# A change to a kernel

A Trainium2 kernel in Tile for eight cores. Each change is traced through the code before it is run; then its result is given, and at the end why.

## The inputs

From the reference program:

~~~python
kernel_name = 'mk_adaln_d1_jaxref_r4_0bc225'
~~~

The reference program's inputs, by name, type and shape, before any split over the cores:

~~~text
L0_attn_x: bfloat16 [8, 2048, 256]
L0_attn_w_qkv: bfloat16 [256, 1536]
L0_attn_b_qkv: bfloat16 [1536]
L0_attn_w_fc: bfloat16 [512, 256]
L0_attn_b_fc: bfloat16 [256]
L0_attn_gamma: bfloat16 [256]
L0_attn_beta: bfloat16 [256]
L0_ffn_W_r: bfloat16 [256, 256]
L0_ffn_W_k: bfloat16 [256, 256]
L0_ffn_W_v: bfloat16 [256, 256]
L0_ffn_mu_r: bfloat16 [256]
L0_ffn_mu_k: bfloat16 [256]
L0_c: bfloat16 [8, 256]
L0_wmod: bfloat16 [256, 1536]
~~~

## The kernel

This version passes the check below.

~~~python
import concourse.bass as bass
from concourse import mybir
from concourse.libnrt import PhysicalAddress, get_dma_mask_from_physical, logical_to_physical_core_id
BF = mybir.dt.bfloat16
F32 = mybir.dt.float32
A = mybir.ActivationFunctionType
O = mybir.AluOpType
AX = mybir.AxisListType
ET = mybir.EngineType
ALL = ("core_a", "core_b", "hbm")
NP = 8
NARM = 512
DL = 0.25
def input_shard_spec():
    return {"L0_attn_x": (ALL, None, None), "L0_c": (ALL, None)}
def kernel(tc, ins, outs):
    nc = tc.nc
    V, S, G, PE = nc.vector, nc.scalar, nc.gpsimd, nc.tensor
    out = outs[0]
    x = ins["L0_attn_x"]
    xv = x[0].rearrange("(b j p) d -> b p j d", p=128, j=2)
    xq = x[0].rearrange("(q j p) d -> q p j d", p=128, j=4)
    ov = out.rearrange("b (u j p) d -> u p b j d", p=128, j=2)
    with tc.sbuf_pool(name="cst", bufs=1) as cst, tc.sbuf_pool(name="wk", bufs=3) as wk, \
            tc.sbuf_pool(name="wk6", bufs=6) as wk6, \
            tc.psum_pool(name="ps", bufs=1) as ps:
        def C(shape, dt, name):
            return cst.tile(shape, dt, name=name)
        def P(shape, dt, name, tag, bufs):
            return ps.tile(shape, dt, name=name, tag=tag, bufs=bufs)
        X = [C([128, 4, 256], BF, f"X{q}") for q in range(4)]
        XH = [C([128, 2, 258], BF, f"XH{b}") for b in range(8)]
        XB = [C([128, 2, 256], BF, f"XB{b}") for b in range(8)]
        XT = [C([128, 2, 512], BF, f"XT{q}") for q in range(4)]
        H = [C([128, 2, 2 + 256], BF, f"H{u}") for u in range(NP)]
        every = [C([128, 7, 2, 256], BF, f"ev{u}") for u in range(NP)]
        mine = [C([128, 2, 256], BF, f"mine{u}") for u in range(NP)]
        row = lambda n: ins[n].rearrange("(o n) -> o n", o=1)
        nc.sync.dma_start(out=X[0][:, 0:2], in_=xv[0])
        nc.sync.dma_start(out=X[0][:, 2:4], in_=xv[1])
        for q in range(1, 4):
            nc.sync.dma_start(out=X[q][:], in_=xq[q])
        crow = C([1, 256], BF, "crow")
        S.dma_start(out=crow[:], in_=ins["L0_c"][:, :])
        brow = C([1, 1536], BF, "brow")
        S.dma_start(out=brow[:], in_=row("L0_attn_b_qkv"))
        bfc = C([1, 256], BF, "bfc")
        S.dma_start(out=bfc[:], in_=row("L0_attn_b_fc"))
        wm = ins["L0_wmod"].rearrange("(k p) n -> p k n", p=128)
        wmA = C([128, 2, 512], BF, "wmA")
        nc.sync.dma_start(out=wmA[:], in_=wm[:, :, 0:512])
        wqkv = C([128, 2, 1536], BF, "wqkv")
        nc.sync.dma_start(out=wqkv[:], in_=ins["L0_attn_w_qkv"].rearrange("(k p) n -> p k n", p=128))
        wmB = C([128, 2, 1024], BF, "wmB")
        nc.sync.dma_start(out=wmB[:], in_=wm[:, :, 512:1536])
        wfc = C([128, 4, 256], BF, "wfc")
        nc.sync.dma_start(out=wfc[:], in_=ins["L0_attn_w_fc"].rearrange("(k p) n -> p k n", p=128))
        gbb = C([128, 2, 256], BF, "gbb")
        for i, n in enumerate(("L0_attn_gamma", "L0_attn_beta")):
            nc.sync.dma_start(out=gbb[:, i, :], in_=row(n).broadcast_to([128, 256]))
        mu_rows = C([1, 2, 256], BF, "mu_rows")
        nc.sync.dma_start(out=mu_rows[:, 0, :], in_=row("L0_ffn_mu_r"))
        nc.sync.dma_start(out=mu_rows[:, 1, :], in_=row("L0_ffn_mu_k"))
        wf = []
        for n in ("W_r", "W_k", "W_v"):
            t = C([128, 2, 256], BF, n)
            nc.sync.dma_start(out=t[:], in_=ins[f"L0_ffn_{n}"].rearrange("(k p) n -> p k n", p=128))
            wf.append(t)
        man = tc.manual_schedule(engines={ET.PE, ET.Activation, ET.DVE, ET.Pool})
        man.__enter__()
        ones = C([128, 512], BF, "ones")
        V.memset(ones[:], 1.0)
        hcol = C([128, 4], BF, "hcol")
        V.memset(hcol[:, 0:1], 0.5)
        V.memset(hcol[:, 1:2], -1.0 / 256)
        V.memset(hcol[:, 2:3], 1.0 / (256 * DL))
        mhalf = C([128, 2], F32, "mhalf")
        V.memset(mhalf[:], -0.5)
        for b in range(8):
            V.memset(XH[b][:, :, 256:258], 1.0)
        V.memset(H[0][:, :, 0:2], 0.0)
        ident = C([128, 128], BF, "ident")
        G.memset(ident[:], 0.0)
        G.affine_select(out=ident[:], in_=ident[:], pattern=[[-1, 128]], compare_op=O.not_equal,
                        fill=1.0, base=0, channel_multiplier=1)
        bqb, bkb = C([33, 512], BF, "bqb"), C([33, 512], BF, "bkb")
        G.memset(bqb[:], 0.0)
        G.memset(bkb[:], 0.0)
        ab = C([128, 4, 128], BF, "ab")
        V.memset(ab[:], 0.0)
        jrow = C([128, 2], F32, "jrow")
        S.activation(jrow[:], mhalf[:], A.Tanh)
        def fill(n, tag="pt"):
            w = P([128, 512], F32, "fill", tag, 2)
            for _ in range(n):
                PE.matmul(w[:], ones[:, 0:128], ones[:], start=True, stop=True)
        gp = [P([128, 512], F32, f"g{k}", "pa", 2) for k in range(2)]
        sts = [C([128, 2, 6], F32, f"st{b}") for b in range(8)]
        mvs = [C([128, 2, 2], F32, f"mv{b}") for b in range(8)]
        ves = [C([128, 2], F32, f"ve{b}") for b in range(8)]
        nms = [C([128, 2], F32, f"nm{b}") for b in range(8)]
        rss = [C([128, 2], F32, f"rs{b}") for b in range(8)]
        nbs = [C([128, 2], F32, f"nb{b}") for b in range(8)]
        def xt(t):
            return X[t // 4][:, t % 4, :]
        def bn(t):
            V.bn_stats(sts[t // 2][:, t % 2, :], xt(t))
        def ag(b):
            for j in range(2):
                V.bn_aggr(mvs[b][:, j, :], sts[b][:, j, :])
        def vn(b):
            V.tensor_scalar(ves[b][:], mvs[b][:, :, 1], 1e-5, None, O.add)
            V.tensor_scalar(nms[b][:], mvs[b][:, :, 0], -1.0, None, O.mult)
            G.tensor_tensor(rss[b][:], ves[b][:], mhalf[:], O.pow)
            if b != 6:
                G.tensor_tensor(nbs[b][:], nms[b][:], rss[b][:], O.mult)
        def apply_act(t):
            b, j = t // 2, t % 2
            S.activation(XH[b][:, j, 0:256], xt(t), A.Identity, bias=nbs[b][:, j:j + 1], scale=rss[b][:, j:j + 1])
        def apply_dve(t):
            b, j = t // 2, t % 2
            V.tensor_scalar(XH[b][:, j, 0:256], xt(t), mvs[b][:, j, 0:1], rss[b][:, j:j + 1], O.subtract, O.mult)
        def gram(t):
            b, j = t // 2, t % 2
            for k in range(2):
                PE.matmul(gp[k][:, k * 128:257], XH[b][:, j, k * 128:(k + 1) * 128], XH[b][:, j, k * 128:257], start=t == 0, stop=t == 15)
        def xtr(q, tag="pt"):
            r = []
            for k in range(2):
                tp = P([128, 512], BF, "tpx", tag, 2)
                for j in range(4):
                    PE.transpose(tp[:, j * 128:(j + 1) * 128], XH[2 * q + j // 2][:, j % 2, k * 128:(k + 1) * 128], ident[:])
                r.append(tp)
            return r
        def xev(q, r, eng):
            for k in range(2):
                if eng[k] == "a":
                    S.activation(XT[q][:, k, :], r[k][:], A.Copy, bias=DL)
                else:
                    V.tensor_scalar(XT[q][:, k, :], r[k][:], DL, None, O.add)
        fill(9)
        ccol = P([128, 2], F32, "ccol", "pv", 1)
        for k in range(2):
            PE.matmul(ccol[:, k:k + 1], crow[:, k * 128:(k + 1) * 128], hcol[0:1, 0:1], start=True, stop=True)
        fill(1)
        th = C([128, 2], F32, "thc")
        sl = C([128, 2], F32, "sl")
        shl = C([128, 2, 4], BF, "shl")
        mc = C([128, 4], F32, "mc")
        ca1 = C([128, 2], F32, "ca1")
        sahl = C([128, 2, 4], BF, "sahl")
        S.activation(th[:], ccol[:], A.Tanh)
        bn(0)
        bn(1)
        ag(0)
        bn(2)
        vn(0)
        bn(3)
        ag(1)
        apply_act(0)
        apply_act(1)
        bn(4)
        vn(1)
        bn(5)
        V.scalar_tensor_tensor(sl[:], th[:], 1.0, ccol[:], O.add, O.mult)
        ag(2)
        V.tensor_copy(shl[:, :, 0], sl[:])
        bn(6)
        V.tensor_tensor(shl[:, :, 1], sl[:], shl[:, :, 0], O.subtract)
        V.tensor_scalar(shl[:, :, 2], shl[:, :, 0], -DL, None, O.mult)
        vn(2)
        bn(7)
        ag(3)
        for t in range(2, 6):
            apply_act(t)
        gram(0)
        fill(1)
        gram(1)
        fill(1)
        gram(2)
        fill(1)
        gram(3)
        mcp = P([128, 4, 2], F32, "mcp", "pv", 1)
        for a in range(4):
            for k in range(2):
                PE.matmul(mcp[:, a, :], wmA[:, k, a * 128:(a + 1) * 128], shl[:, k, 0:2], start=k == 0, stop=k == 1)
        bn(8)
        vn(3)
        bn(9)
        ag(4)
        V.tensor_reduce(mc[:], mcp[:], AX.X, O.add)
        bn(10)
        vn(4)
        V.tensor_scalar(ca1[:], mc[:, 2:4], 1.0, None, O.add)
        V.tensor_copy(sahl[:, :, 0], mc[:, 0:2])
        bn(11)
        ag(5)
        V.tensor_tensor(sahl[:, :, 1], mc[:, 0:2], sahl[:, :, 0], O.subtract)
        V.scalar_tensor_tensor(sahl[:, :, 2], ca1[:], -DL, mc[:, 0:2], O.mult, O.add)
        V.tensor_scalar(sahl[:, :, 2], sahl[:, :, 2], 1.0 / (256 * DL), None, O.mult)
        bn(12)
        vn(5)
        bn(13)
        ag(6)
        wkp, wqd, wvd = C([128, 2, 512], BF, "wkp"), C([128, 2, 512], BF, "wqd"), C([128, 2, 512], BF, "wvd")
        def wscale(dst, off, k):
            V.tensor_scalar(dst[:, k, :], wqkv[:, k, off:off + 512], ca1[:, k:k + 1], None, O.mult)
        bn(14)
        vn(6)
        bn(15)
        ag(7)
        vn(7)
        wscale(wkp, 512, 0)
        wscale(wkp, 512, 1)
        apply_dve(12)
        apply_dve(13)
        wscale(wqd, 0, 0)
        wscale(wqd, 0, 1)
        apply_dve(15)
        wscale(wvd, 1024, 0)
        wscale(wvd, 1024, 1)
        for t in range(6, 12):
            apply_act(t)
        apply_act(14)
        bqf, bkf = C([1, 512], F32, "bqf"), C([1, 512], F32, "bkf")
        bps = [P([128, 512], F32, nm, "pk", 2) for nm in ("bq", "bk")]
        gz = P([128, 2, 256], F32, "gz", "pr", 1)
        work = []
        for w, off in ((0, 0), (1, 512)):
            work.append(lambda w=w, off=off: PE.matmul(bps[w][:], ones[0:1, 0:128], brow[:, off:off + 512], start=True, stop=False))
            for k in range(2):
                for h in range(2):
                    work.append(lambda w=w, off=off, k=k, h=h: PE.matmul(bps[w][:], sahl[:, k, h:h + 1].broadcast_to([128, 128]),
                                                                        wqkv[:, k, off:off + 512], start=False, stop=k == 1 and h == 1))
        for i, o in ((0, 0), (1, 768)):
            for n in range(4):
                k, h = n // 2, n % 2
                work.append(lambda i=i, o=o, n=n, k=k, h=h: PE.matmul(gz[:, i, :], shl[:, k, h:h + 1].broadcast_to([128, 128]),
                                                                     wmB[:, k, o:o + 256], start=n == 0, stop=n == 3))
        for t in range(4, 16):
            gram(t)
            if t < 8:
                fill(1)
            elif t < 13:
                for _ in range(2):
                    work.pop(0)()
            elif t == 13:
                while work:
                    work.pop(0)()
        S.activation(bqb[32:33, :], bps[0][32:33, :], A.Copy)
        fill(2)
        gabs, gsg = C([128, 2, 256], F32, "gabs"), C([128, 2, 256], F32, "gsg")
        g2 = C([128, 2, 256], F32, "g2")
        gs = C([128, 2, 258], BF, "gs")
        wfm = C([128, 4], F32, "wfm")
        jk4 = C([128, 256], BF, "jk4")
        wfcc = C([128, 4, 256], BF, "wfcc")
        for p in range(3):
            V.tensor_scalar(jk4[:], wfc[:, p, :], 1.0 / 256, 0.0, O.mult, O.add, accum_out=wfm[:, p:p + 1])
        S.activation(bqf[:], bps[0][0:1, :], A.Copy)
        V.tensor_copy(gs[:, 0, 0:257], gp[0][:, 0:257])
        S.activation(gs[:, 1, 128:257], gp[1][:, 128:257], A.Copy)
        S.activation(gabs[:, 0, :], gz[:, 0, :], A.Abs, scale=2.0)
        tb = P([128, 128], BF, "tb", "pt", 2)
        PE.transpose(tb[:], gs[:, 0, 128:256], ident[:])
        V.tensor_copy(gs[:, 1, 0:128], tb[:])
        V.tensor_scalar(gsg[:], gz[:], 0.0, 0.5, O.is_ge, O.subtract)
        tsb = C([128, 2, 512], BF, "tsb")
        tz = {}
        for m in (1, 0):
            t = tz[m] = P([128, 512], F32, "tz", "pt", 2)
            for k in range(2):
                PE.matmul(t[:], gs[:, k, m * 128:(m + 1) * 128], wkp[:, k, :], start=k == 0, stop=k == 1)
        rws = []
        for w in (wqd, wkp):
            rw = P([128, 512], F32, "rw", "pa", 2)
            for k in range(2):
                PE.matmul(rw[:], gs[:, k, 256:257].broadcast_to([128, 128]), w[:, k, :], start=k == 0, stop=k == 1)
            rws.append(rw)
        S.activation(tsb[:, 1, :], tz[1][:], A.Copy)
        V.tensor_copy(tsb[:, 0, :], tz[0][:])
        S.activation(bkb[0:1, :], bps[1][0:1, :], A.Copy)
        V.tensor_copy(bqb[0:1, :], rws[0][0:1, :])
        S.activation(bkb[32:33, :], rws[1][32:33, :], A.Copy)
        S.activation(bkf[:], bps[1][0:1, :], A.Copy, scale=2048.0)
        V.scalar_tensor_tensor(g2[:, 0, :], gabs[:, 0, :], 0.5, gsg[:, 0, :], O.max, O.mult)
        V.tensor_scalar(jk4[:], wfc[:, 3, :], 1.0 / 256, 0.0, O.mult, O.add, accum_out=wfm[:, 3:4])
        for p in range(4):
            V.tensor_scalar(wfcc[:, p, :], wfc[:, p, :], wfm[:, p:p + 1], None, O.subtract)
        S.activation(gabs[:, 1, :], gz[:, 1, :], A.Abs, scale=2.0)
        gg, gbeta = C([128, 256], BF, "gg"), C([128, 256], BF, "gbeta")
        G.tensor_tensor(gbeta[:], gbb[:, 1, :], g2[:, 0, :], O.mult)
        G.tensor_tensor(gg[:], gbb[:, 0, :], g2[:, 0, :], O.mult)
        def xb(b):
            for j in range(2):
                G.tensor_tensor(XB[b][:, j, :], xt(2 * b + j), gbeta[:], O.add)
        for b in range(4):
            xb(b)
        bvp = P([128, 4], F32, "bvp", "pr", 1)
        for p in range(4):
            c = slice(1024 + p * 128, 1024 + (p + 1) * 128)
            PE.matmul(bvp[:, p:p + 1], brow[:, c], hcol[0:1, 2:3], start=True, stop=False)
            for k in range(2):
                PE.matmul(bvp[:, p:p + 1], wqkv[:, k, c], sahl[:, k, 2:3], start=False, stop=k == 1)
        scp = P([128, 4, 64], F32, "scp", "pv", 1)
        hs = [(p, h, slice(p * 128 + h * 64, p * 128 + h * 64 + 64), scp[h * 64:h * 64 + 64, p, :]) for p in range(4) for h in range(2)]
        for p, h, c, o in hs:
            for k in range(2):
                PE.matmul(o, wqd[:, k, c], tsb[:, k, c], start=p == 0 and k == 0, stop=False)
        for p, h, c, o in hs:
            PE.matmul(o, bqb[:, c], bkb[:, c], start=False, stop=False)
        for p, h, c, o in hs:
            PE.matmul(o, bqf[:, c], bkf[:, c], start=False, stop=p == 3)
        tv = []
        for h2 in range(2):
            t = P([128, 2, 256], BF, "tv", "pt", 2)
            for i in range(2):
                p = 2 * h2 + i
                for k in range(2):
                    PE.transpose(t[:, i, k * 128:(k + 1) * 128], wvd[:, k, p * 128:(p + 1) * 128], ident[:])
            tv.append(t)
        rr = P([128, 256], F32, "rr", "pa", 2)
        PE.matmul(rr[:], ones[0:1, 0:128], bfc[:], start=True, stop=False)
        for k in range(2):
            PE.matmul(rr[:], shl[:, k, 0:1].broadcast_to([128, 128]), wmA[:, k, 0:256], start=False, stop=False)
            PE.matmul(rr[:], shl[:, k, 2:3].broadcast_to([128, 128]), wmA[:, k, 256:512], start=False, stop=k == 1)
        r0 = xtr(0, "pk")
        mup = P([128, 8], F32, "mup", "pr", 1)
        for a in range(2):
            for k in range(2):
                PE.matmul(mup[:, 2 * a + k:2 * a + k + 1], mu_rows[:, a, k * 128:(k + 1) * 128], ones[0:1, 0:1], start=True, stop=True)
        fill(4, "pa")
        mq = C([128, 4], F32, "mq")
        cb1 = C([128, 2], F32, "cb1")
        mu, mu1 = C([128, 4], F32, "mu"), C([128, 4], F32, "mu1")
        wrc, wrp = C([128, 2, 256], BF, "wrc"), C([128, 2, 256], BF, "wrp")
        wkc, wkpv = C([128, 2, 256], BF, "wkc"), C([128, 2, 256], BF, "wkpv")
        wvf = C([128, 2, 256], BF, "wvf")
        def ffn_t(a):
            t = P([128, 2, 256], BF, "tpf", "pt", 2)
            for k in range(2):
                for m in range(2):
                    PE.transpose(t[:, k, m * 128:(m + 1) * 128], wf[a][:, m, k * 128:(k + 1) * 128], ident[:])
            return t
        mx, ex = C([128, 4], F32, "mx"), C([128, 4, 64], F32, "ex")
        sm, rec = C([128, 4], F32, "sm"), C([128, 4], F32, "rec")
        V.tensor_reduce(mx[:], scp[:], AX.X, O.max)
        V.tensor_tensor(ex[:], scp[:], mx[:].unsqueeze(2).broadcast_to([128, 4, 64]), O.subtract)
        S.activation(ex[:], ex[:], A.Exp, scale=0.125)
        bvs = C([128, 4], F32, "bvs")
        V.tensor_copy(bvs[:], bvp[:])
        wvt = C([128, 4, 256], BF, "wvt")
        V.tensor_scalar(wvt[:, 0, :], tv[0][:, 0, :], bvs[:, 0:1], None, O.add)
        for p in (2, 3):
            S.activation(wvt[:, p, :], tv[1][:, p - 2, :], A.Identity, bias=bvs[:, p:p + 1])
        V.tensor_reduce(sm[:], ex[:], AX.X, O.add)
        V.reciprocal(rec[:], sm[:])
        for h in range(2):
            r = slice(h * 64, h * 64 + 64)
            V.tensor_tensor(ab[r, :, r], ex[r], rec[r].unsqueeze(2).broadcast_to([64, 4, 64]), O.mult)
        V.tensor_scalar(wvt[:, 1, :], tv[0][:, 1, :], bvs[:, 1:2], None, O.add)
        rsum, rneg = C([128, 1], F32, "rsum"), C([128, 2], F32, "rneg")
        rrs = C([128, 256], F32, "rrs")
        S.activation(rrs[:], rr[:], A.Copy, scale=1.0 / (256 * DL), accum_out=rsum[:])
        xev(0, r0, "aa")
        dic = C([128, 2, 256], F32, "dic")
        vts = C([128, 4, 256], BF, "vts")
        vps = []
        for h2 in range(2):
            vp = P([128, 2, 256], F32, "vp", "pk", 2)
            for i in range(2):
                PE.matmul(vp[:, i, :], ab[:, 2 * h2 + i, :], wvt[:, 2 * h2 + i, :], start=True, stop=True)
            vps.append(vp)
        V.tensor_scalar(rneg[:], ca1[:], rsum[:], -1.0 / 256, O.add, O.mult)
        V.tensor_copy(vts[:, 0:2, :], vps[0][:])
        S.activation(vts[:, 2:4, :], vps[1][:], A.Copy)
        for k in range(2):
            V.tensor_scalar(dic[:, k, :], rrs[:], rneg[:, k:k + 1], None, O.add)
        for k in range(2):
            V.scalar_tensor_tensor(dic[:, k, k * 128:(k + 1) * 128], ident[:], ca1[:, k:k + 1],
                                   dic[:, k, k * 128:(k + 1) * 128], O.mult, O.add)
        V.tensor_copy(mu[:], mup[:, 0:4])
        V.tensor_scalar(mu1[:], mup[:, 0:4], -1.0, 1.0, O.mult, O.add)
        tk = ffn_t(1)
        tr_ = ffn_t(0)
        for k in range(2):
            S.activation(wkc[:, k, :], tk[:, k, :], A.Copy, scale=mu[:, 2 + k:3 + k])
        for k in range(2):
            S.activation(wrc[:, k, :], tr_[:, k, :], A.Copy, scale=mu[:, k:k + 1])
        msb = C([128, 2, 256], BF, "msb")
        mps = []
        for k in range(2):
            mp = P([128, 256], F32, "mp", "pk", 2)
            for p in range(4):
                PE.matmul(mp[:], vts[:, p, k * 128:(k + 1) * 128], wfcc[:, p, :], start=p == 0, stop=p == 3)
            mps.append(mp)
        mcq = P([128, 4, 2], F32, "mcq", "pv", 1)
        for a in range(4):
            for k in range(2):
                PE.matmul(mcq[:, a, :], wmB[:, k, 256 + a * 128:256 + (a + 1) * 128], shl[:, k, 0:2], start=k == 0, stop=k == 1)
        fill(1, "pa")
        for k in range(2):
            V.tensor_tensor(msb[:, k, :], mps[k][:], dic[:, k, :], O.add)
        V.tensor_reduce(mq[:], mcq[:], AX.X, O.add)
        sb_c = mq[:, 0:2]
        for k in range(2):
            V.tensor_scalar(wkpv[:, k, :], tk[:, k, :], mu1[:, 2 + k:3 + k], None, O.mult)
        V.tensor_scalar(cb1[:], mq[:, 2:4], 1.0, None, O.add)
        for k in range(2):
            V.tensor_scalar(wrp[:, k, :], tr_[:, k, :], mu1[:, k:k + 1], None, O.mult)
        V.scalar_tensor_tensor(g2[:, 1, :], gabs[:, 1, :], 0.5, gsg[:, 1, :], O.max, O.mult)
        def ffn_v():
            t = ffn_t(2)
            for k in range(2):
                V.scalar_tensor_tensor(wvf[:, k, :], t[:, k, :], 0.5, g2[:, 1, :], O.mult, O.mult)
        x1s, pks, prs, kas, ths, pys, r1s, mv2s, r2s = {}, {}, {}, {}, {}, {}, {}, {}, {}
        def stA_pe(u):
            q, j0 = u // 2, 2 * (u % 2)
            py = pys[u] = P([128, 2, 256], F32, "py", "pa", 2)
            for i in range(2):
                for k in range(2):
                    PE.matmul(py[:, i, :], XT[q][:, k, (j0 + i) * 128:(j0 + i + 1) * 128], msb[:, k, :], start=k == 0, stop=k == 1)
        def stA(u):
            ss = wk.tile([128, 2], F32, name="ss")
            jk = wk.tile([128, 256], BF, name="jk")
            for i in range(2):
                S.activation(jk[:], pys[u][:, i, :], A.Square, scale=1.0 / 16, accum_out=ss[:, i:i + 1])
            return ss
        def stA_eps(u, ss):
            v1 = wk.tile([128, 2], F32, name="v1")
            r1 = r1s[u] = wk.tile([128, 2], F32, name="r1")
            V.tensor_scalar(v1[:], ss[:], 1e-6, None, O.add)
            G.tensor_tensor(r1[:], v1[:], mhalf[:], O.pow)
        def stB(u):
            py, r1 = pys.pop(u), r1s.pop(u)
            t1 = wk.tile([128, 2, 256], BF, name="t1")
            for i in range(2):
                V.scalar_tensor_tensor(t1[:, i, :], py[:, i, :], r1[:, i:i + 1], gg[:], O.mult, O.mult)
            x1 = x1s[u] = wk6.tile([128, 2, 256], BF, name="x1")
            V.tensor_tensor(x1[:], t1[:], XB[u][:], O.add)
            st = wk.tile([128, 2, 6], F32, name="st2")
            mv = mv2s[u] = wk.tile([128, 2, 2], F32, name="mv2")
            for i in range(2):
                V.bn_stats(st[:, i, :], x1[:, i, :])
            for i in range(2):
                V.bn_aggr(mv[:, i, :], st[:, i, :])
            v2 = wk.tile([128, 2], F32, name="v2")
            r2 = r2s[u] = wk.tile([128, 2], F32, name="r2")
            nm = wk.tile([128, 1], F32, name="nm2")
            nb = wk.tile([128, 1], F32, name="nb2")
            V.tensor_scalar(v2[:], mv[:, :, 1], 1e-5, None, O.add)
            V.tensor_scalar(nm[:], mv[:, 1, 0:1], -1.0, None, O.mult)
            G.tensor_tensor(r2[:], v2[:], mhalf[:], O.pow)
            G.tensor_tensor(nb[:], nm[:], r2[:, 1:2], O.mult)
            return nb
        n2s, pts = {}, {}
        def stC_n2(u, nb):
            n2 = n2s[u] = wk.tile([128, 2, 256], BF, name="n2")
            mv, r2, x1 = mv2s.pop(u), r2s.pop(u), x1s[u]
            V.tensor_scalar(n2[:, 0, :], x1[:, 0, :], mv[:, 0, 0:1], r2[:, 0:1], O.subtract, O.mult)
            S.activation(n2[:, 1, :], x1[:, 1, :], A.Identity, bias=nb[:], scale=r2[:, 1:2])
        def stC_tr(u):
            n2 = n2s.pop(u)
            pt = P([128, 2, 256], BF, "pth", "pt", 2)
            for i in range(2):
                for k in range(2):
                    PE.transpose(pt[:, k, i * 128:(i + 1) * 128], n2[:, i, k * 128:(k + 1) * 128], ident[:])
            for k in range(2):
                S.activation(H[u][:, k, 2:258], pt[:, k, :], A.Identity, bias=sb_c[:, k:k + 1], scale=cb1[:, k:k + 1])
            if u + 1 < NP:
                G.tensor_copy(H[u + 1][:, :, 1:2], H[u][:, :, 257:258])
        def stD_k(u):
            pk = P([128, 2, 256], F32, "pk", "pk", 2)
            for d in range(2):
                n = 0
                for k in range(2):
                    for w, sh in ((wkpv, 1), (wkc, 0)):
                        PE.matmul(pk[:, d, :], w[:, k, d * 128:(d + 1) * 128], H[u][:, k, 2 - sh:258 - sh], start=n == 0, stop=n == 3)
                        n += 1
            kr = wk.tile([128, 2, 256], BF, name="kr")
            S.activation(kr[:], pk[:], A.Relu)
            return kr
        def stD_sq(u, kr):
            ka = kas[u] = wk.tile([128, 2, 256], BF, name="ka")
            G.tensor_tensor(ka[:], kr[:], kr[:], O.mult)
        def stD_r(u):
            pr = P([128, 2, 256], F32, "pr", "pr", 1)
            for i in range(2):
                n = 0
                for k in range(2):
                    for w, sh in ((wrp, 1), (wrc, 0)):
                        a = 2 + i * 128 - sh
                        PE.matmul(pr[:, i, :], H[u][:, k, a:a + 128], w[:, k, :], start=n == 0, stop=n == 3)
                        n += 1
            th = ths[u] = wk.tile([128, 2, 256], BF, name="th")
            S.activation(th[:], pr[:], A.Tanh, scale=0.5)
        def stE_pe(u):
            ka = kas.pop(u)
            pv = P([128, 2, 256], F32, "pv", "pv", 1)
            for i in range(2):
                for k in range(2):
                    PE.matmul(pv[:, i, :], ka[:, k, i * 128:(i + 1) * 128], wvf[:, k, :], start=k == 0, stop=k == 1)
            return pv
        def stE(u, pv):
            pd = wk.tile([128, 2, 256], BF, name="pd")
            V.scalar_tensor_tensor(pd[:], ths.pop(u)[:], 1.0, pv[:], O.add, O.mult)
            V.tensor_tensor(mine[u][:], pd[:], x1s.pop(u)[:], O.add)
        with tc.collective(replica_groups=[list(range(8))], shared_outs=[t[:] for t in every], sems=NP,
                           alternate_barrier_sems=True) as cc:
            def send(u):
                for arm in tc.SwitchCoreId([ET.Pool, ET.SP], n=NARM):
                    r = arm.logical % 8
                    if r == 0:
                        cc.wait_entry_barrier(synchronizes=[every[u][:]])
                        cc.wait_inc(cc.sems[u], 3 * 16 + 4 * 8, acquire=[every[u][:]])
                        nc.sync.dma_start(out=ov[u][:, 0], in_=mine[u][:])
                        for i in range(2):
                            nc.sync.dma_start(out=ov[u][:, 1:8, i], in_=every[u][:, :, i])
                    else:
                        root = logical_to_physical_core_id(arm.logical - r, arm.node_id_4, trn_type="TRN2")
                        pa = PhysicalAddress.from_phys(root, node_id=arm.node_id_4)
                        mask = get_dma_mask_from_physical(arm.pa.phys, root)
                        cc.remote_dma(every[u][:, r - 1], mine[u][:], remote_sem=cc.sems[u], pid=pa.pnc,
                                      routing_id=pa.rid, dma_engine_mask=mask)
            for i in range(NP + 3):
                a, b, d, e = i, i - 1, i - 2, i - 3
                if a < NP:
                    stA_pe(a)
                    ss = stA(a)
                if 0 <= b < NP:
                    nb = stB(b)
                if a < NP:
                    stA_eps(a, ss)
                if e >= 0:
                    pv = stE_pe(e)
                if 0 <= d < NP:
                    kr = stD_k(d)
                    stD_sq(d, kr)
                    stD_r(d)
                if e >= 0:
                    stE(e, pv)
                if 0 <= b < NP:
                    stC_n2(b, nb)
                    stC_tr(b)
                if i < 3:
                    r = xtr(i + 1)
                    xev(i + 1, r, "aa")
                if i == 0:
                    ffn_v()
                if i + 4 < NP:
                    xb(i + 4)
                if e >= 0:
                    send(e)
        man.__exit__(None, None, None)
~~~

## The check

Each version is built for the chip and then run in the instruction-level simulator with its race detector on. The run must end, and the outputs must be finite and agree with the reference within bounds. A version can fail by a data race, a semaphore race, a deadlock, NaN or inf, wrong values, a read of memory that it has not written, or a refusal by the build. The simulator fills memory that was never written with NaN and refuses most reads of bytes that still belong to an earlier tile. Tile gives a tile its slot at its first write; tiles of one tag take their slots in the order in which the code first writes them, while other ready work may be reordered; a deadlock over slots is found when the kernel is built.

## Change 1, to the kernel above

~~~diff
--- before.py
+++ after.py
@@ -49,10 +49,10 @@
         wm = ins["L0_wmod"].rearrange("(k p) n -> p k n", p=128)
         wmA = C([128, 2, 512], BF, "wmA")
         nc.sync.dma_start(out=wmA[:], in_=wm[:, :, 0:512])
+        wmB = C([128, 2, 1024], BF, "wmB")
+        nc.sync.dma_start(out=wmB[:], in_=wm[:, :, 512:1536])
         wqkv = C([128, 2, 1536], BF, "wqkv")
         nc.sync.dma_start(out=wqkv[:], in_=ins["L0_attn_w_qkv"].rearrange("(k p) n -> p k n", p=128))
-        wmB = C([128, 2, 1024], BF, "wmB")
-        nc.sync.dma_start(out=wmB[:], in_=wm[:, :, 512:1536])
         wfc = C([128, 4, 256], BF, "wfc")
         nc.sync.dma_start(out=wfc[:], in_=ins["L0_attn_w_fc"].rearrange("(k p) n -> p k n", p=128))
         gbb = C([128, 2, 256], BF, "gbb")
@@ -173,13 +173,18 @@
         ag(3)
         for t in range(2, 6):
             apply_act(t)
+        bqf, bkf = C([1, 512], F32, "bqf"), C([1, 512], F32, "bkf")
+        bps = [P([128, 512], F32, nm, "pk", 2) for nm in ("bq", "bk")]
+        gz = P([128, 2, 256], F32, "gz", "pr", 1)
         gram(0)
         fill(1)
         gram(1)
         fill(1)
         gram(2)
         fill(1)
+        PE.matmul(bps[0][:], ones[0:1, 0:128], brow[:, 0:512], start=True, stop=False)
         gram(3)
+        PE.matmul(bps[1][:], ones[0:1, 0:128], brow[:, 512:1024], start=True, stop=False)
         mcp = P([128, 4, 2], F32, "mcp", "pv", 1)
         for a in range(4):
             for k in range(2):
@@ -210,61 +215,60 @@
         bn(15)
         ag(7)
         vn(7)
+        gabs, gsg = C([128, 2, 256], F32, "gabs"), C([128, 2, 256], F32, "gsg")
+        g2 = C([128, 2, 256], F32, "g2")
+        wfm = C([128, 4], F32, "wfm")
+        jk4 = C([128, 256], BF, "jk4")
+        wfcc = C([128, 4, 256], BF, "wfcc")
+        def wmean(p):
+            V.tensor_scalar(jk4[:], wfc[:, p, :], 1.0 / 256, 0.0, O.mult, O.add, accum_out=wfm[:, p:p + 1])
+        def gate(i):
+            V.tensor_scalar(gsg[:, i, :], gz[:, i, :], 0.0, 0.5, O.is_ge, O.subtract)
+            V.scalar_tensor_tensor(g2[:, i, :], gabs[:, i, :], 0.5, gsg[:, i, :], O.max, O.mult)
         wscale(wkp, 512, 0)
-        wscale(wkp, 512, 1)
         apply_dve(12)
         apply_dve(13)
-        wscale(wqd, 0, 0)
-        wscale(wqd, 0, 1)
+        wscale(wkp, 512, 1)
         apply_dve(15)
-        wscale(wvd, 1024, 0)
-        wscale(wvd, 1024, 1)
-        for t in range(6, 12):
-            apply_act(t)
-        apply_act(14)
-        bqf, bkf = C([1, 512], F32, "bqf"), C([1, 512], F32, "bkf")
-        bps = [P([128, 512], F32, nm, "pk", 2) for nm in ("bq", "bk")]
-        gz = P([128, 2, 256], F32, "gz", "pr", 1)
         work = []
-        for w, off in ((0, 0), (1, 512)):
-            work.append(lambda w=w, off=off: PE.matmul(bps[w][:], ones[0:1, 0:128], brow[:, off:off + 512], start=True, stop=False))
-            for k in range(2):
-                for h in range(2):
-                    work.append(lambda w=w, off=off, k=k, h=h: PE.matmul(bps[w][:], sahl[:, k, h:h + 1].broadcast_to([128, 128]),
-                                                                        wqkv[:, k, off:off + 512], start=False, stop=k == 1 and h == 1))
         for i, o in ((0, 0), (1, 768)):
             for n in range(4):
                 k, h = n // 2, n % 2
                 work.append(lambda i=i, o=o, n=n, k=k, h=h: PE.matmul(gz[:, i, :], shl[:, k, h:h + 1].broadcast_to([128, 128]),
                                                                      wmB[:, k, o:o + 256], start=n == 0, stop=n == 3))
-        for t in range(4, 16):
+        for w, off in ((0, 0), (1, 512)):
+            for k in range(2):
+                for h in range(2):
+                    work.append(lambda w=w, off=off, k=k, h=h: PE.matmul(bps[w][:], sahl[:, k, h:h + 1].broadcast_to([128, 128]),
+                                                                        wqkv[:, k, off:off + 512], start=False, stop=k == 1 and h == 1))
+        for t in range(4, 8):
+            if t > 5:
+                apply_act(t)
             gram(t)
-            if t < 8:
-                fill(1)
-            elif t < 13:
-                for _ in range(2):
-                    work.pop(0)()
-            elif t == 13:
-                while work:
-                    work.pop(0)()
+            for _ in range(2):
+                work.pop(0)()
+        for t in range(8, 12):
+            apply_act(t)
+        S.activation(gabs[:], gz[:], A.Abs, scale=2.0)
+        apply_act(14)
+        gate(0)
+        for t in range(8, 16):
+            gram(t)
+            work.pop(0)()
         S.activation(bqb[32:33, :], bps[0][32:33, :], A.Copy)
-        fill(2)
-        gabs, gsg = C([128, 2, 256], F32, "gabs"), C([128, 2, 256], F32, "gsg")
-        g2 = C([128, 2, 256], F32, "g2")
+        fill(1)
         gs = C([128, 2, 258], BF, "gs")
-        wfm = C([128, 4], F32, "wfm")
-        jk4 = C([128, 256], BF, "jk4")
-        wfcc = C([128, 4, 256], BF, "wfcc")
-        for p in range(3):
-            V.tensor_scalar(jk4[:], wfc[:, p, :], 1.0 / 256, 0.0, O.mult, O.add, accum_out=wfm[:, p:p + 1])
-        S.activation(bqf[:], bps[0][0:1, :], A.Copy)
         V.tensor_copy(gs[:, 0, 0:257], gp[0][:, 0:257])
         S.activation(gs[:, 1, 128:257], gp[1][:, 128:257], A.Copy)
-        S.activation(gabs[:, 0, :], gz[:, 0, :], A.Abs, scale=2.0)
+        S.activation(bkb[0:1, :], bps[1][0:1, :], A.Copy)
         tb = P([128, 128], BF, "tb", "pt", 2)
         PE.transpose(tb[:], gs[:, 0, 128:256], ident[:])
+        wmean(0)
         V.tensor_copy(gs[:, 1, 0:128], tb[:])
-        V.tensor_scalar(gsg[:], gz[:], 0.0, 0.5, O.is_ge, O.subtract)
+        wscale(wqd, 0, 0)
+        wscale(wqd, 0, 1)
+        wmean(1)
+        gate(1)
         tsb = C([128, 2, 512], BF, "tsb")
         tz = {}
         for m in (1, 0):
@@ -279,29 +283,34 @@
             rws.append(rw)
         S.activation(tsb[:, 1, :], tz[1][:], A.Copy)
         V.tensor_copy(tsb[:, 0, :], tz[0][:])
-        S.activation(bkb[0:1, :], bps[1][0:1, :], A.Copy)
+        S.activation(bqf[:], bps[0][0:1, :], A.Copy)
         V.tensor_copy(bqb[0:1, :], rws[0][0:1, :])
         S.activation(bkb[32:33, :], rws[1][32:33, :], A.Copy)
         S.activation(bkf[:], bps[1][0:1, :], A.Copy, scale=2048.0)
-        V.scalar_tensor_tensor(g2[:, 0, :], gabs[:, 0, :], 0.5, gsg[:, 0, :], O.max, O.mult)
-        V.tensor_scalar(jk4[:], wfc[:, 3, :], 1.0 / 256, 0.0, O.mult, O.add, accum_out=wfm[:, 3:4])
-        for p in range(4):
-            V.tensor_scalar(wfcc[:, p, :], wfc[:, p, :], wfm[:, p:p + 1], None, O.subtract)
-        S.activation(gabs[:, 1, :], gz[:, 1, :], A.Abs, scale=2.0)
+        wscale(wvd, 1024, 0)
+        wscale(wvd, 1024, 1)
+        wmean(2)
+        wmean(3)
         gg, gbeta = C([128, 256], BF, "gg"), C([128, 256], BF, "gbeta")
         G.tensor_tensor(gbeta[:], gbb[:, 1, :], g2[:, 0, :], O.mult)
         G.tensor_tensor(gg[:], gbb[:, 0, :], g2[:, 0, :], O.mult)
         def xb(b):
             for j in range(2):
                 G.tensor_tensor(XB[b][:, j, :], xt(2 * b + j), gbeta[:], O.add)
-        for b in range(4):
-            xb(b)
-        bvp = P([128, 4], F32, "bvp", "pr", 1)
+        xb(0)
+        xb(1)
+        for p in range(4):
+            G.tensor_scalar(wfcc[:, p, :], wfc[:, p, :], wfm[:, p:p + 1], None, O.subtract)
+        xb(2)
+        xb(3)
+        bvp = P([128, 512], F32, "bvp", "pr", 1)
         for p in range(4):
             c = slice(1024 + p * 128, 1024 + (p + 1) * 128)
             PE.matmul(bvp[:, p:p + 1], brow[:, c], hcol[0:1, 2:3], start=True, stop=False)
             for k in range(2):
                 PE.matmul(bvp[:, p:p + 1], wqkv[:, k, c], sahl[:, k, 2:3], start=False, stop=k == 1)
+        for _ in range(5):
+            PE.matmul(bvp[:, 256:512], ones[:, 0:128], ones[:, 0:256], start=True, stop=True)
         scp = P([128, 4, 64], F32, "scp", "pv", 1)
         hs = [(p, h, slice(p * 128 + h * 64, p * 128 + h * 64 + 64), scp[h * 64:h * 64 + 64, p, :]) for p in range(4) for h in range(2)]
         for p, h, c, o in hs:
@@ -329,7 +338,7 @@
         for a in range(2):
             for k in range(2):
                 PE.matmul(mup[:, 2 * a + k:2 * a + k + 1], mu_rows[:, a, k * 128:(k + 1) * 128], ones[0:1, 0:1], start=True, stop=True)
-        fill(4, "pa")
+        fill(1, "pa")
         mq = C([128, 4], F32, "mq")
         cb1 = C([128, 2], F32, "cb1")
         mu, mu1 = C([128, 4], F32, "mu"), C([128, 4], F32, "mu1")
@@ -348,7 +357,7 @@
         V.tensor_tensor(ex[:], scp[:], mx[:].unsqueeze(2).broadcast_to([128, 4, 64]), O.subtract)
         S.activation(ex[:], ex[:], A.Exp, scale=0.125)
         bvs = C([128, 4], F32, "bvs")
-        V.tensor_copy(bvs[:], bvp[:])
+        V.tensor_copy(bvs[:], bvp[:, 0:4])
         wvt = C([128, 4, 256], BF, "wvt")
         V.tensor_scalar(wvt[:, 0, :], tv[0][:, 0, :], bvs[:, 0:1], None, O.add)
         for p in (2, 3):
@@ -372,21 +381,15 @@
                 PE.matmul(vp[:, i, :], ab[:, 2 * h2 + i, :], wvt[:, 2 * h2 + i, :], start=True, stop=True)
             vps.append(vp)
         V.tensor_scalar(rneg[:], ca1[:], rsum[:], -1.0 / 256, O.add, O.mult)
+        V.tensor_scalar(dic[:, 0, :], rrs[:], rneg[:, 0:1], None, O.add)
         V.tensor_copy(vts[:, 0:2, :], vps[0][:])
         S.activation(vts[:, 2:4, :], vps[1][:], A.Copy)
-        for k in range(2):
-            V.tensor_scalar(dic[:, k, :], rrs[:], rneg[:, k:k + 1], None, O.add)
+        V.tensor_scalar(dic[:, 1, :], rrs[:], rneg[:, 1:2], None, O.add)
         for k in range(2):
             V.scalar_tensor_tensor(dic[:, k, k * 128:(k + 1) * 128], ident[:], ca1[:, k:k + 1],
                                    dic[:, k, k * 128:(k + 1) * 128], O.mult, O.add)
-        V.tensor_copy(mu[:], mup[:, 0:4])
-        V.tensor_scalar(mu1[:], mup[:, 0:4], -1.0, 1.0, O.mult, O.add)
         tk = ffn_t(1)
         tr_ = ffn_t(0)
-        for k in range(2):
-            S.activation(wkc[:, k, :], tk[:, k, :], A.Copy, scale=mu[:, 2 + k:3 + k])
-        for k in range(2):
-            S.activation(wrc[:, k, :], tr_[:, k, :], A.Copy, scale=mu[:, k:k + 1])
         msb = C([128, 2, 256], BF, "msb")
         mps = []
         for k in range(2):
@@ -401,6 +404,12 @@
         fill(1, "pa")
         for k in range(2):
             V.tensor_tensor(msb[:, k, :], mps[k][:], dic[:, k, :], O.add)
+        V.tensor_copy(mu[:], mup[:, 0:4])
+        V.tensor_scalar(mu1[:], mup[:, 0:4], -1.0, 1.0, O.mult, O.add)
+        for k in range(2):
+            S.activation(wkc[:, k, :], tk[:, k, :], A.Copy, scale=mu[:, 2 + k:3 + k])
+        for k in range(2):
+            S.activation(wrc[:, k, :], tr_[:, k, :], A.Copy, scale=mu[:, k:k + 1])
         V.tensor_reduce(mq[:], mcq[:], AX.X, O.add)
         sb_c = mq[:, 0:2]
         for k in range(2):
@@ -408,103 +417,111 @@
         V.tensor_scalar(cb1[:], mq[:, 2:4], 1.0, None, O.add)
         for k in range(2):
             V.tensor_scalar(wrp[:, k, :], tr_[:, k, :], mu1[:, k:k + 1], None, O.mult)
-        V.scalar_tensor_tensor(g2[:, 1, :], gabs[:, 1, :], 0.5, gsg[:, 1, :], O.max, O.mult)
         def ffn_v():
             t = ffn_t(2)
             for k in range(2):
                 V.scalar_tensor_tensor(wvf[:, k, :], t[:, k, :], 0.5, g2[:, 1, :], O.mult, O.mult)
-        x1s, pks, prs, kas, ths, pys, r1s, mv2s, r2s = {}, {}, {}, {}, {}, {}, {}, {}, {}
+        x1s, pks, prs, kas, ths, pys, r1s, mv2s, r2s, sss, v1s, sts2 = ({} for _ in range(12))
+        v2s, nm2s, nb2s, n2s, pts, krs, pvs, pds = ({} for _ in range(8))
         def stA_pe(u):
             q, j0 = u // 2, 2 * (u % 2)
             py = pys[u] = P([128, 2, 256], F32, "py", "pa", 2)
             for i in range(2):
                 for k in range(2):
                     PE.matmul(py[:, i, :], XT[q][:, k, (j0 + i) * 128:(j0 + i + 1) * 128], msb[:, k, :], start=k == 0, stop=k == 1)
-        def stA(u):
-            ss = wk.tile([128, 2], F32, name="ss")
+        def stA_sq(u):
+            ss = sss[u] = wk.tile([128, 2], F32, name="ss")
             jk = wk.tile([128, 256], BF, name="jk")
             for i in range(2):
                 S.activation(jk[:], pys[u][:, i, :], A.Square, scale=1.0 / 16, accum_out=ss[:, i:i + 1])
-            return ss
-        def stA_eps(u, ss):
-            v1 = wk.tile([128, 2], F32, name="v1")
+        def stA_eps(u):
+            v1 = v1s[u] = wk.tile([128, 2], F32, name="v1")
+            V.tensor_scalar(v1[:], sss.pop(u)[:], 1e-6, None, O.add)
+        def stA_pow(u):
             r1 = r1s[u] = wk.tile([128, 2], F32, name="r1")
-            V.tensor_scalar(v1[:], ss[:], 1e-6, None, O.add)
-            G.tensor_tensor(r1[:], v1[:], mhalf[:], O.pow)
-        def stB(u):
+            G.tensor_tensor(r1[:], v1s.pop(u)[:], mhalf[:], O.pow)
+        def stB_1(u):
             py, r1 = pys.pop(u), r1s.pop(u)
             t1 = wk.tile([128, 2, 256], BF, name="t1")
+            x1 = x1s[u] = wk6.tile([128, 2, 256], BF, name="x1")
+            st = sts2[u] = wk.tile([128, 2, 6], F32, name="st2")
             for i in range(2):
                 V.scalar_tensor_tensor(t1[:, i, :], py[:, i, :], r1[:, i:i + 1], gg[:], O.mult, O.mult)
-            x1 = x1s[u] = wk6.tile([128, 2, 256], BF, name="x1")
-            V.tensor_tensor(x1[:], t1[:], XB[u][:], O.add)
-            st = wk.tile([128, 2, 6], F32, name="st2")
-            mv = mv2s[u] = wk.tile([128, 2, 2], F32, name="mv2")
+            for i in range(2):
+                V.tensor_tensor(x1[:, i, :], t1[:, i, :], XB[u][:, i, :], O.add)
             for i in range(2):
                 V.bn_stats(st[:, i, :], x1[:, i, :])
-            for i in range(2):
-                V.bn_aggr(mv[:, i, :], st[:, i, :])
-            v2 = wk.tile([128, 2], F32, name="v2")
-            r2 = r2s[u] = wk.tile([128, 2], F32, name="r2")
-            nm = wk.tile([128, 1], F32, name="nm2")
-            nb = wk.tile([128, 1], F32, name="nb2")
+        def stB_ag(u, i):
+            if i == 0:
+                mv2s[u] = wk.tile([128, 2, 2], F32, name="mv2")
+            V.bn_aggr(mv2s[u][:, i, :], sts2[u][:, i, :])
+        def stB_v(u):
+            mv = mv2s[u]
+            v2 = v2s[u] = wk.tile([128, 2], F32, name="v2")
+            nm = nm2s[u] = wk.tile([128, 1], F32, name="nm2")
             V.tensor_scalar(v2[:], mv[:, :, 1], 1e-5, None, O.add)
             V.tensor_scalar(nm[:], mv[:, 1, 0:1], -1.0, None, O.mult)
-            G.tensor_tensor(r2[:], v2[:], mhalf[:], O.pow)
-            G.tensor_tensor(nb[:], nm[:], r2[:, 1:2], O.mult)
-            return nb
-        n2s, pts = {}, {}
-        def stC_n2(u, nb):
+        def stB_pow(u):
+            r2 = r2s[u] = wk.tile([128, 2], F32, name="r2")
+            nb = nb2s[u] = wk.tile([128, 1], F32, name="nb2")
+            G.tensor_tensor(r2[:], v2s.pop(u)[:], mhalf[:], O.pow)
+            G.tensor_tensor(nb[:], nm2s.pop(u)[:], r2[:, 1:2], O.mult)
+        def stC_n2(u):
             n2 = n2s[u] = wk.tile([128, 2, 256], BF, name="n2")
-            mv, r2, x1 = mv2s.pop(u), r2s.pop(u), x1s[u]
+            mv, r2, nb, x1 = mv2s.pop(u), r2s.pop(u), nb2s.pop(u), x1s[u]
             V.tensor_scalar(n2[:, 0, :], x1[:, 0, :], mv[:, 0, 0:1], r2[:, 0:1], O.subtract, O.mult)
             S.activation(n2[:, 1, :], x1[:, 1, :], A.Identity, bias=nb[:], scale=r2[:, 1:2])
         def stC_tr(u):
             n2 = n2s.pop(u)
-            pt = P([128, 2, 256], BF, "pth", "pt", 2)
+            pt = pts[u] = P([128, 2, 256], BF, "pth", "pt", 2)
             for i in range(2):
                 for k in range(2):
                     PE.transpose(pt[:, k, i * 128:(i + 1) * 128], n2[:, i, k * 128:(k + 1) * 128], ident[:])
+        def stC_h(u):
+            pt = pts.pop(u)
             for k in range(2):
                 S.activation(H[u][:, k, 2:258], pt[:, k, :], A.Identity, bias=sb_c[:, k:k + 1], scale=cb1[:, k:k + 1])
+        def stC_carry(u):
             if u + 1 < NP:
                 G.tensor_copy(H[u + 1][:, :, 1:2], H[u][:, :, 257:258])
         def stD_k(u):
-            pk = P([128, 2, 256], F32, "pk", "pk", 2)
+            pk = pks[u] = P([128, 2, 256], F32, "pk", "pk", 2)
             for d in range(2):
                 n = 0
                 for k in range(2):
-                    for w, sh in ((wkpv, 1), (wkc, 0)):
+                    for w, sh in ((wkc, 0), (wkpv, 1)):
                         PE.matmul(pk[:, d, :], w[:, k, d * 128:(d + 1) * 128], H[u][:, k, 2 - sh:258 - sh], start=n == 0, stop=n == 3)
                         n += 1
-            kr = wk.tile([128, 2, 256], BF, name="kr")
-            S.activation(kr[:], pk[:], A.Relu)
-            return kr
-        def stD_sq(u, kr):
+        def stD_relu(u):
+            kr = krs[u] = wk.tile([128, 2, 256], BF, name="kr")
+            S.activation(kr[:], pks.pop(u)[:], A.Relu)
+        def stD_sq(u):
+            kr = krs.pop(u)
             ka = kas[u] = wk.tile([128, 2, 256], BF, name="ka")
             G.tensor_tensor(ka[:], kr[:], kr[:], O.mult)
         def stD_r(u):
-            pr = P([128, 2, 256], F32, "pr", "pr", 1)
+            pr = prs[u] = P([128, 2, 256], F32, "pr", "pr", 1)
             for i in range(2):
                 n = 0
                 for k in range(2):
-                    for w, sh in ((wrp, 1), (wrc, 0)):
+                    for w, sh in ((wrc, 0), (wrp, 1)):
                         a = 2 + i * 128 - sh
                         PE.matmul(pr[:, i, :], H[u][:, k, a:a + 128], w[:, k, :], start=n == 0, stop=n == 3)
                         n += 1
+        def stD_tanh(u):
             th = ths[u] = wk.tile([128, 2, 256], BF, name="th")
-            S.activation(th[:], pr[:], A.Tanh, scale=0.5)
+            S.activation(th[:], prs.pop(u)[:], A.Tanh, scale=0.5)
         def stE_pe(u):
             ka = kas.pop(u)
-            pv = P([128, 2, 256], F32, "pv", "pv", 1)
+            pv = pvs[u] = P([128, 2, 256], F32, "pv", "pv", 1)
             for i in range(2):
                 for k in range(2):
                     PE.matmul(pv[:, i, :], ka[:, k, i * 128:(i + 1) * 128], wvf[:, k, :], start=k == 0, stop=k == 1)
-            return pv
-        def stE(u, pv):
-            pd = wk.tile([128, 2, 256], BF, name="pd")
-            V.scalar_tensor_tensor(pd[:], ths.pop(u)[:], 1.0, pv[:], O.add, O.mult)
-            V.tensor_tensor(mine[u][:], pd[:], x1s.pop(u)[:], O.add)
+        def stE_pd(u):
+            pd = pds[u] = wk.tile([128, 2, 256], BF, name="pd")
+            V.scalar_tensor_tensor(pd[:], ths.pop(u)[:], 1.0, pvs.pop(u)[:], O.add, O.mult)
+        def stE_out(u):
+            V.tensor_tensor(mine[u][:], pds.pop(u)[:], x1s.pop(u)[:], O.add)
         with tc.collective(replica_groups=[list(range(8))], shared_outs=[t[:] for t in every], sems=NP,
                            alternate_barrier_sems=True) as cc:
             def send(u):
@@ -522,33 +539,46 @@
                         mask = get_dma_mask_from_physical(arm.pa.phys, root)
                         cc.remote_dma(every[u][:, r - 1], mine[u][:], remote_sem=cc.sems[u], pid=pa.pnc,
                                       routing_id=pa.rid, dma_engine_mask=mask)
-            for i in range(NP + 3):
-                a, b, d, e = i, i - 1, i - 2, i - 3
-                if a < NP:
+            on = lambda u: 0 <= u < NP
+            for i in range(NP + 4):
+                a, b, c, d, e = i, i - 1, i - 2, i - 3, i - 4
+                if on(c):
+                    stC_n2(c)
+                if on(a):
                     stA_pe(a)
-                    ss = stA(a)
-                if 0 <= b < NP:
-                    nb = stB(b)
-                if a < NP:
-                    stA_eps(a, ss)
-                if e >= 0:
-                    pv = stE_pe(e)
-                if 0 <= d < NP:
-                    kr = stD_k(d)
-                    stD_sq(d, kr)
+                    stA_sq(a)
+                if on(b):
+                    stB_1(b)
+                    stB_ag(b, 0)
+                if on(d):
+                    stD_k(d)
+                    stD_relu(d)
+                if on(a):
+                    stA_eps(a)
+                    stA_pow(a)
+                if on(b):
+                    stB_ag(b, 1)
+                if on(e):
+                    stE_pe(e)
+                    stE_pd(e)
+                if on(b):
+                    stB_v(b)
+                    stB_pow(b)
+                if on(c):
+                    stC_tr(c)
+                    stC_h(c)
+                    stC_carry(c)
+                if on(e):
+                    stE_out(e)
+                    send(e)
+                if on(d):
                     stD_r(d)
-                if e >= 0:
-                    stE(e, pv)
-                if 0 <= b < NP:
-                    stC_n2(b, nb)
-                    stC_tr(b)
+                    stD_tanh(d)
+                    stD_sq(d)
                 if i < 3:
-                    r = xtr(i + 1)
-                    xev(i + 1, r, "aa")
-                if i == 0:
+                    xev(i + 1, xtr(i + 1), "aa")
+                if i == 2:
                     ffn_v()
-                if i + 4 < NP:
+                if 4 <= i + 4 < NP:
                     xb(i + 4)
-                if e >= 0:
-                    send(e)
         man.__exit__(None, None, None)
~~~

### Trace

1. Hunks in order.
 - The `wmB` load moves ahead of `wqkv`.
 - `bps` (tag "pk", 2 slots) and `gz` (tag "pr", 1 slot) are created earlier. The two `brow` matmuls are issued around `gram(3)`.
 - `wscale`, `apply_*` and `work` are reordered, with helpers `wmean` and `gate`. `gabs` becomes one activation.
 - `bqf`, `bkb`, `wqd`, `wvd` and the `wfm` means move. `wfcc` goes to `G`.
 - `bvp` grows to [128, 512] with five filler matmuls. `fill(4, "pa")` becomes `fill(1, "pa")`.
 - `dic`, `mu`, `wkc` and `wrc` move.
 - The stages are split, the loop runs `NP + 4` trips, and `send` precedes `stD_sq`. `ffn_v` moves to trip 2.

2. Does the `work` list empty exactly? It holds 2·4 `gz` items and then 2·2·2 `bps` items, 16 in all. Trips t=4..7 pop two each, which is 8 and exactly the `gz` items. Trips t=8..15 pop one each, 8 more. The last `bps[1]` item (k=1, h=1, stop) pops at t=15, before `S.activation(bkb[0:1, :], bps[1][0:1, :], ...)`.

3. Do the accumulation flags survive? `bps[0]` gets its `start=True` before `gram(3)` and then four matmuls with `start=False`. The Trainium skill's PSUM page says a first-flag matmul clears the bits of its own 2 KiB bank. Each `bps` tile fills a whole bank, and grams, fills, `mcp` and `gz` use tags "pa", "pt", "pv" and "pr", so no foreign start lands there. In `gz`, half 0 finishes its four matmuls at t=5 before half 1 starts at t=6. The second start clears bits only, and half 0 receives no later matmul. In `bvp`, the five fillers write columns 256:512 with a start after all four groups have closed, so columns 0:4 keep their data.

4. Are all XH tiles written before their grams, and can the new order lock? The ACT order is apply 2..5, 6, 7, 8..11, then `gabs`, then 14. `gabs` needs `gz`, popped by t=7, whose PE predecessors are grams 4..7 with applies 4..7, all earlier on ACT. `gram(8)`..`gram(11)` need applies that sit before `gabs`. `gram(12)`, `gram(13)` and `gram(15)` use `apply_dve`, issued on V before `gate(0)`, and 14 is on ACT after `gabs`. `nbs[6]` is never written, but tiles 12 and 13 use `mvs`; tile 14 is b=7, for which `vn(7)` writes `nbs`. There is no cycle.

5. When is `gz`'s only "pr" slot released to `bvp`? The last reader is `gate(1)`, on V after the `tb` copy, two `wscale` calls and `wmean(1)`. V there needs only `gp`, `tb`, `ca1`, `wqkv`, `wfc` and `gabs`; PE reaches `bvp` after `tz` and `rw`. `rw` needs `wqd`, which V writes before `gate(1)`. V's next waits, `tz[0]` and `rws[0]`, are on PE before `bvp`. That closes.

6. `bqf` now comes after `tsb[:, 1, :]` on ACT. The "pk" slots are next taken by `xtr(0, "pk")`, which PE issues after the scp matmuls that already wait for `bqf` and `bkf`. `bqb` row 0, row 32, `bkb` row 0 and row 32 are all written before the `bqb`/`bkb` matmuls; the remaining rows come from the early memsets.

7. `G.tensor_scalar(wfcc...)` takes SBUF bf16 input, an SBUF [128, 1] fp32 scalar and bf16 output. No PSUM operand appears, so the GPSIMD restriction is not touched. `wfm[:, 0:4]` is filled by `wmean(0)`..`wmean(3)`, all issued earlier. The reader is `mp`, later on PE. `jk4` is rewritten on V only.

8. `mu` moved behind `msb`. `mup` holds "pr" until those V copies; the next "pr" tile is `stD_r(0)` at trip 3. `wkc`/`wrc` on ACT wait for `mu`, V's `mu` follows `msb`, and `msb` waits on `mps`, fed by `vts` whose ACT copy is earlier. `tk` and `tr_` keep both "pt" slots until `wkpv` and `wrp`. The next "pt" user is `xtr(1)` at the end of trip 0, after those V lines. No wait points backwards.

9. Names: the first unpack lists 12 dictionaries for `range(12)`, the second 8 for `range(8)`. Each is filled before it is popped, for instance `nb2s[u]` in `stB_pow` at trip u+1 and read in `stC_n2` at trip u+2.

10. Slots by trip.
 - Trip 0 writes py(0). Trip 1 writes py(1) and `stB_1(0)` drains py(0). Trip 2 writes py(2), whose slot V released in trip 1.
 - `x1(u)` lives from trip u+1 to u+4, at most four at once of six.
 - `th` and `ka` last from trip u+3 to u+4 in three slots, and `mv2`, `r2`, `nb2` from u+1 to u+2.
 - pr(d) is drained by `stD_tanh` in its own trip, pv(e) by `stE_pd`, pk(d) by `stD_relu`.
 - "pt" at trip 2: `stC_tr(0)`, two for `xtr(3)`, one for `ffn_v`. Each waits on ACT or V reads issued earlier than the next need.

11. Does a middle trip, i=5 (a=5, b=4, c=3, d=2, e=1), close a circle? PE: py(5), pk(2), pv(1), pth(3), pr(2). pv(1) needs `ka(1)` from Pool at trip 4 and `wvf` from trip 2. V: n2, `stB_1`, `stB_ag`, eps, `stB_ag`, pd, v, out. pd(1) needs pv(1), behind pk(2) on PE. pk(2) needs H[2], written at trip 4. Pool's `stA_pow` needs `stA_eps`, which needs ACT squares on py(5). All arrows point earlier. At the last trip, i=11, only e=7 is on.

12. Do H columns exist? `stD_k(u)` reads columns 1:257 and 2:258. Column 1 of H[u] comes from `stC_carry(u-1)` at trip u+1, and `stC_h(u)` at u+2 fills 2:258; reading is at u+3. H[0] column 1 is memset. The swapped weight order only changes the order of the products, and with it which one starts and which one stops the group.

13. Does `send(e)` before `stD_sq(d)` block Pool in a circle? `mine[e]` is written by `stE_out(e)` on V in the same trip, and its inputs are already past Pool's queue. A root that waits delays only its own Pool; the sums it awaits, 3·16 + 4·8, come from other cores whose sends do not read the root's later work. Counts, semaphores and buffers are unchanged, one index per u. The barrier's internals are not printed.

14. `XB[b]` for b≥4 is written at trip b-4 and read at trip b+1. `xb(0..3)` precede the loop. `XT[3]` is written at trip 2 and read at trip 6.

15. Weighing: no place leads to a failure. The riskiest new access is the fillers inside `bvp`'s bank between its groups and the V read. It closes because the groups have stopped, starts clear bits and not data, and `V.tensor_copy(bvs[:], bvp[:, 0:4])` is traced after the fillers on a bank that Tile serializes. A pass is expected; residual doubt lies in the collective's hidden waits on Pool.

Verdict before the run: it passes the check (chance of passing: 86 in 100).

### Result

The version passed the check.

## Why change 1 passed

A near version read memory that it had not written, or went out of bounds:

~~~text
concourse.bass_interp.WorkerFailure: Worker process crashed during simulation: 1 (exit code 1), 2 (exit code 1), 3 (exit code 1), 4 (exit code 1), 5 (exit code 1), 6 (exit code 1), 7 (exit code 1), 8 (exit code 1)
Worker 1 raised RuntimeError: Attempt to read data for psum tensor gz_331 (id: 8) accessed memory that's uninitialized
(The other workers' errors are in this exception's `raised`, and on stderr.)
~~~

From that version to this one:

~~~diff
--- before.py
+++ after.py
@@ -231,9 +231,4 @@
         wscale(wkp, 512, 1)
         apply_dve(15)
-        for t in range(6, 12):
-            apply_act(t)
-        S.activation(gabs[:], gz[:], A.Abs, scale=2.0)
-        apply_act(14)
-        gate(0)
         work = []
         for i, o in ((0, 0), (1, 768)):
@@ -247,9 +242,18 @@
                     work.append(lambda w=w, off=off, k=k, h=h: PE.matmul(bps[w][:], sahl[:, k, h:h + 1].broadcast_to([128, 128]),
                                                                         wqkv[:, k, off:off + 512], start=False, stop=k == 1 and h == 1))
-        for t in range(4, 16):
+        for t in range(4, 8):
+            if t > 5:
+                apply_act(t)
             gram(t)
-            for _ in range(2 if t < 8 else 1):
+            for _ in range(2):
                 work.pop(0)()
-        assert not work
+        for t in range(8, 12):
+            apply_act(t)
+        S.activation(gabs[:], gz[:], A.Abs, scale=2.0)
+        apply_act(14)
+        gate(0)
+        for t in range(8, 16):
+            gram(t)
+            work.pop(0)()
         S.activation(bqb[32:33, :], bps[0][32:33, :], A.Copy)
         fill(1)
~~~

The easiest place to break was the first read of `gz`. Appending to `work` issues nothing: each lambda writes PSUM only when `work.pop(0)()` calls it. In the near version `S.activation(gabs[:], gz[:], A.Abs, scale=2.0)` and `gate(0)` stood above `work = []`, so both readers were traced before any `gz` matmul existed. Tile derives dependencies from the accesses already traced, so no producer was there to wait for. The message reports a read of uninitialized `gz_331`. It names no instruction; the reader is the `gabs` activation, since the first line of `gate(0)`, traced after it, reads the same bank of `gz` on V and Tile serializes that pair.

In the passing version `for t in range(4, 8)` pops two items a trip. The list starts with 2·4 `gz` items, so all eight writes are issued by t=7, and half 1 closes with its `stop` there. Only then come the `gabs` read and `gate(0)`.

The split also makes no circle: the applies for tiles 4 to 7 stand ahead of `gabs` on ACT, so grams 4 to 7, which precede the last `gz` matmuls on PE, never wait behind it. The one `bps` item popped on each of t=8..15 empties the list before `bps` is read. The rule is the message's, applied to the code's order. The simulator pass settles nothing about the chip.

The trace in hindsight. Steps 2 and 4 decided it: eight `gz` items by t=7, then the `gabs` read. Step 4 asked about a lock, though, and step 15 named the `bvp` fillers as riskiest instead of this first read.

Step 5 is false in "V there needs only `gp`, `tb`, `ca1`, `wqkv`, `wfc` and `gabs`": `gate(1)` also reads `gz`, complete by t=7.

Step 13 is false in "A root that waits delays only its own Pool": `cc.wait_inc` only declares the count of 3·16 + 4·8 = 80 and holds no engine; the two later DMAs that read `every[u]` wait for it.

The pass settles, for the simulator, step 15's doubt about the collective. Step 13's barrier internals rested on lines not printed.

To carry over. When matmuls are deferred as lambdas in a work list and a reader of their PSUM tile is moved earlier, count the pops issued before that reader; a lambda appended but not called has written nothing.
